# A change to a kernel

A Trainium2 kernel in raw Bass. Each change is traced through the code before it is run; then its result is given, and at the end why.

## The kernel

This version passes the check below. Parts that the changes do not touch are left out, as marked.

~~~python
from contextlib import ExitStack
import concourse.bass as bass
from concourse import mybir
F32 = mybir.dt.float32
BF16 = mybir.dt.bfloat16
U32 = mybir.dt.uint32
I32 = mybir.dt.int32
ALU = mybir.AluOpType
ACT = mybir.ActivationFunctionType
AX_X = mybir.AxisListType.X
P = 128
EPS = 1e-5
# ... lines 13 to 16 left out
        self.s, self.first_batch, self.causal, self.own_k, self.stream = s, first_batch, causal, own_k, stream
        self.wq, self.wk, self.wv, self.bq, self.bk, self.bv = wq, wk, wv, bq, bk, bv
        self.hw, self.hb, self.n = hw, hb, n
def wait(eng, sem, value):
    if isinstance(value, int) and value <= 0:
        return
    eng.wait_ge(sem, value)
def adaln_block(nc, x_in, params, Wv, bv, Wo, bo, ln1_w, ln1_b, ln2_w, ln2_b, wq, wk, wv, wo, bq, bk, bv2, bo2,
                gate_w, gate_b, e_w1, e_b1, e_w2, e_b2, c_in, wmod, out):
    NB, S, D = x_in.shape
    H = params.shape[0]
    HD = D // H
    TC = S // P
    E = gate_w.shape[2]
    FF = e_w1.shape[3]
    FC = FF // P
    L = gate_w.shape[0]
    HG = 4
    G = H // HG
    PAIRS = H // 2
    STEPS = G * TC
    UNITS = STEPS * HG
    LAG = 8
# ... lines 40 to 49 left out
    STACK_DMAS = 2
    SHIFT_DMAS = 4
    with ExitStack() as ctx:
# ... lines 53 to 59 left out
        yr = sb("yr", [P, NB * S])
# ... lines 61 to 69 left out
        NROW = 12 + 2 * E * FC + 1 + L
        rows = sb("rows", [NROW, P])
        cols = sb("cols", [P, NROW])
        cols_regrouped = sb("cols_regrouped", [P, NROW])
        LN1W, LN1B, LN2W, LN2B, BQ, BK, B1, BV = 0, 2, 4, 6, 8, 10, 12, NROW - 1 - L
        bias_row = sb("bias_row", [P, 1 + L, P])
        gate_bias = sb("gate_bias", [P, L, E])
        gate_sb = sb("gate_sb", [P, L, E])
# ... lines 78 to 85 left out
        w1_sb = sb("w1_sb", [P, E, FF])
# ... lines 87 to 93 left out
        modB = sb("modB", [P, NB, 4, P])
        stats = sb("stats", [P, TC, 6])
        mean_var = sb("mean_var", [P, TC, 2])
        var_eps = sb("var_eps", [P, TC])
        rstd = sb("rstd", [P, TC])
        xn = sb("xn", [P, TC, P])
        hT = sb("hT", [P, S])
# ... lines 101 to 104 left out
        stacks = sb("stacks", [P, 6, PAIRS, S], BF16)
        Qs = [[stacks[:, 2 * n + a] for a in range(2)] for n in range(2)]
        Ks = [stacks[:, 4 + n] for n in range(2)]
# ... lines 108 to 131 left out
        y_sb = sb("y_sb", [P, TC, P])
        yT = sb("yT", [P, S])
        bias_gated = sb("bias_gated", [P, P])
        stats2 = sb("stats2", [P, TC, 6])
        mean_var2 = sb("mean_var2", [P, TC, 2])
        var_eps2 = sb("var_eps2", [P, TC])
        rstd2 = sb("rstd2", [P, TC])
# ... lines 139 to 167 left out
        banks = [psum(f"bank{n}") for n in range(8)]
        AV = banks[5]
        MA, MB = banks[6], banks[7]
        HB = banks[0:4]
        YB = banks[4:6]
        EARLY_LOADS = 16 * (2 + HD + 9)
        LATE_LOADS = 16 * (1 + 2 * L + 6)
        DVE_SILU = 2 * len(Vt) + 2 + 3
        DVE_CONDT = DVE_SILU + 4
        DVE_MODCOL = DVE_CONDT + 4
        DVE_MODROW = DVE_MODCOL + 10
        DVE_WEIGHTS = DVE_MODROW + 4
        ACT_MODB = 3 + NB
        s_ld = sem("early_loaded")
        s_late = sem("late_loaded")
# ... lines 183 to 188 left out
        s_dve0 = sem("dve_setup_chain")
        s_pe0 = sem("pe_setup")
        s_act0 = sem("act_setup")
# ... lines 192 to 202 left out
        outer = Phase(attention_names("o", ("wo_gated", "bias_gated", "stats2_done", "tail_chain", "tail_normed",
                                                       "tail_scaled", "tail_done", "mv2_chain")), first_batch=0, causal=False, own_k=False, stream=xr,
                      wq=tril_block[:, :], wk=None, wv=w_outer[:, 0, :], bq=None, bk=None, bv=cols[:, BV:BV + 1],
                      hw=None, hb=None, n=None)
        layer_sems = attention_names("l")
        layer = [Phase(layer_sems, first_batch=n * NB, causal=True, own_k=True, stream=yr,
                       wq=wq_sb[:, n, :], wk=wk_sb[:, n, :], wv=wv_sb[:, n, :],
                       bq=cols_regrouped[:, BQ + n:BQ + n + 1], bk=cols_regrouped[:, BK + n:BK + n + 1], bv=cols[:, BV + 1 + n:BV + 2 + n],
                       hw=cols[:, LN1W + n:LN1W + n + 1], hb=cols[:, LN1B + n:LN1B + n + 1], n=n) for n in range(2)]
        tok = {n: sem(f"t_{n}") for n in (
            "stats_done", "mv_chain", "rstd_chain", "xn_ready", "xT_ready", "hT_ready", "logits_ready", "logits_copied",
            "gap_ready", "gap_exp", "gate_chain", "combine_ready", "combine_T", "combineT_copied", "b2_ready",
            "b2_added", "hidden", "gelu_done", "expert_out", "accumulated")}
# ... lines 216 to 223 left out
        def tokens(stream, b, c=None):
            if c is None:
                return stream[:, bass.ds(b * S, S)].rearrange("p (c d) -> p c d", c=TC)
            return stream[:, bass.ds(b * S + c * P, P)]
        def batches(eng, ph, body):
# ... lines 229 to 235 left out
        def second_pass(i, q, prev, cur, k, lag):
            if k < lag:
                return i - 1, 1 - q, k + STEPS - lag, prev
            return i, q, k - lag, cur
        def first_banks(ph):
            return 3
        def bank_q(ph, v):
# ... lines 243 to 248 stand in the diff
            return weigh_lag(ph) - LAG
        def first_chunk(ph, k):
            return TC - 1 - k % TC if ph.causal else k % TC
        def first_width(ph, c):
            return (c + 1) * P if ph.causal else S
        def second_low(ph, c):
            return c * P if ph.causal else 0
        block = ctx.enter_context(nc.Block())
        @block.sync
        def _(sp):
# ... lines 259 to 310 left out
            def spill_q(ph, b):
                spill(ph, b, q_parts, q_dram, Q_RUNS, ph.s["q_split"], ph.s["q_spilled"])
            def spill_k(ph, b):
                if ph.own_k:
                    spill(ph, b, k_parts, k_dram, K_RUNS, ph.s["k_split"], ph.s["k_spilled"])
                else:
                    spill(ph, b, q_parts, k_dram, K_RUNS, ph.s["q_split"], ph.s["k_spilled"])
            def stack_q(ph, b, q):
                stack(ph, b, Qs[q], q_dram, ph.s["q_spilled"], ph.s["q_stacked"])
            def stack_k(ph, b, q):
                stack(ph, b, [Ks[q]] * 2, k_dram, ph.s["k_spilled"], ph.s["k_stacked"])
            def shift_rows(ph, b, q, g):
                sp.wait_ge(ph.s["shift_copied"], b * G + g + 1)
                sp.sem_inc(s_own_sp, 1)
# ... lines 325 to 356 stand in the diff
                    n = j * NSLOT + slot
                    sp.sem_inc(s_own_sp, 1)
                    e = sp.value_load(seq_idx[0:1, bass.ds(n, 1)], min_val=0, max_val=E - 1)
                    wait(sp, seq["accumulated"], n - NSLOT + 1)
                    sp.wait_ge(seq["picked"], 1)
# ... lines 362 to 372 left out
        def _(pool):
            chain = [0]
            def link(ins):
                chain[0] += 1
                ins.then_inc(s_pool0, 1)
                pool.wait_ge(s_pool0, chain[0])
# ... lines 379 to 430 left out
            def attention(ph):
                s = ph.s
                def prep(b, piece):
                    if piece == 1:
                        wait(pool, s["xT_ready"], b)
                    normalise(piece, xn[:, :, :], tokens(ph.stream, b - ph.first_batch), mean_var, s["stats_done"],
                              s["rstd_chain"], s["xn_ready"], var_eps, rstd, b)
# ... lines 438 to 450 left out
                def gate_wo(b):
                    wait(pool, s["out_proj"], b)
                    pool.tensor_tensor(wo_gated[:, :].unsqueeze(1), w_outer[:, 1, :].unsqueeze(1),
                                       modB[:, bass.ds(b, 1), 0, :], ALU.mult).then_inc(s["wo_gated"], 1)
                def tail(b):
# ... lines 456 to 463 left out
                    pool.tensor_tensor(t, t, modB[:, bass.ds(b, 1), 1, :].to_broadcast([P, TC, P]), ALU.add)\
                        .then_inc(s["tail_done"], 1)
                def split_q(b, piece):
                    split(piece, q_f, q_parts, s["qf_ready"], s["q_copied"], s["q_split_chain"], s["q_split"], b)
                def split_k(b, piece):
                    split(piece, k_f, k_parts, s["kf_ready"], s["k_copied"], s["k_split_chain"], s["k_split"], b)
                def mask(b, step):
                    wait(pool, s["exp_done"], b * UNITS + (step + 1) * HG)
# ... lines 472 to 515 stand in the diff
            tok_prep(0)
            tok_gap(0)
# ... lines 518 to 525 stand in the diff
            wait(pool, seq["rstd_chain"], 1)
            pool.tensor_tensor(rstd_all[:, :], ve_all[:, :], minus_half[:, :], ALU.pow).then_inc(seq["rstd_ready"], 1)
            wait(pool, seq["gap_ready"], 1)
            pool.tensor_tensor(gap_exp[0:NB, 0:1], e_const[0:NB, 0:1], gap[0:NB, 0:1], ALU.pow).then_inc(seq["gap_exp"], 1)
            def finish(b):
                wait(pool, seq["accumulated"], b * 2 + 2)
# ... lines 532 to 545 left out
        def _(act):
# ... lines 547 to 551 left out
            def attention(ph):
# ... lines 553 to 571 left out
                def copy_q(b):
                    done = [(s["q_stacked"], 16 * STACK_DMAS)] + ([] if ph.own_k else [(s["k_stacked"], 16 * STACK_DMAS)])
                    copy_proj(b, MA, q_f, q_parts, ph.bq, s["q_proj"], s["qf_ready"], s["q_copied"], s["q_split"], done)
                def copy_k(b):
                    copy_proj(b, MB, k_f, k_parts, ph.bk, s["k_proj"], s["kf_ready"], s["k_copied"], s["k_split"],
                              [(s["k_stacked"], 16 * STACK_DMAS)])
                def exp(b, step, n):
                    u = step * HG + n
                    act.wait_ge(s["scores_k"], b * UNITS + u + 1)
                    wait(act, s["av_done"], b * STEPS + step + 1 - (TC if ph.causal else 2))
                    w = S - second_low(ph, step % TC)
                    act.activation(probs(ph, step)[:, n, :], bank_k(ph, u)[:, 0:w], ACT.Exp, scale=SCALE).then_inc(s["exp_done"], 1)
                def copy_av(b, g):
                    act.wait_ge(s["av_done"], b * STEPS + TC * (g + 1))
                    wait(act, s["heads_sel"], b * G + g - 1)
                    act.activation(av_sb[g % 2][:, :], AV[:, :], ACT.Copy).then_inc(s["av_copied"], 1)
                def copy_v(b, q):
                    act.wait_ge(s["v_proj"], b + 1)
                    wait(act, s["av_done"], (b - 1) * STEPS)
                    act.activation(Vt[q][:, :, :, 0:HD].rearrange("p c h d -> p (c h) d"),
                                   MA[:, :].rearrange("p (n d) -> p n d", d=HD), ACT.Copy).then_inc(s["v_ready"], 1)
# ... lines 593 to 642 stand in the diff
                        if f == 0:
                            wait(act, tok["expert_out"], b * E + e - 1)
                        act.activation(hid[e % 2][:, f, :], HB[f][:, :], ACT.Gelu,
                                       bias=cols[:, B1 + u:B1 + u + 1]).then_inc(tok["gelu_done"], 1)
            tok_hT(0)
            tok_experts(0)
            tok_hT(1)
# ... lines 650 to 658 stand in the diff
                act.activation(hT_all[:, b * S:(b + 1) * S], (MA, MB)[b % 2][:, :], ACT.Identity, bias=cols[:, LN2B + 1:LN2B + 2],
                               scale=cols[:, LN2W + 1:LN2W + 2], accum_out=hsum[:, b:b + 1]).then_inc(seq["hT_ready"], 1)
            def seq_experts(j):
                for slot in range(NSLOT):
# ... lines 663 to 665 left out
                    for f in range(FC):
                        act.wait_ge(seq["hidden"], n * FC + f + 1)
                        act.activation(hid[slot % 2][:, f, :], HB[f][:, :], ACT.Gelu,
                                       bias=b1_slot[slot][:, f:f + 1]).then_inc(seq["gelu_done"], 1)
# ... lines 670 to 673 left out
        def _(dve):
            chain = [0]
            def link(ins):
                chain[0] += 1
                ins.then_inc(s_dve0, 1)
                dve.wait_ge(s_dve0, chain[0])
# ... lines 680 to 742 left out
            def attention(ph):
                s = ph.s
                def stats_of(b):
                    if ph is outer:
                        dve.wait_ge(s_x, 16 * (NB - 1))
                    wait(dve, s["xn_ready"], b)
                    statistics(ph.stream, b - ph.first_batch, stats, mean_var, s["mv_chain"], s["stats_done"], b)
# ... lines 750 to 773 left out
                def copy_shift(b, g):
                    dve.wait_ge(s["max_T"], b * G + g + 1)
                    wait(dve, rows_shifted(ph, g), (b * (G // 2) + g // 2) * (16 * SHIFT_DMAS))
                    dve.tensor_copy(shift[g % 2][:, :], MA[:, :].bitcast(BF16)[0:2 * HG, 0:S]).then_inc(s["shift_copied"], 1)
                def normalise_heads(b, g):
# ... lines 779 to 784 left out
                    dve.tensor_tensor(y_sb[:, :, 32 * g:32 * g + 32].rearrange("p c (h d) -> p c h d", d=HD),
                                      m[:, :, 0:32].rearrange("p c (h d) -> p c h d", d=HD),
                                      recip[:, :, :].unsqueeze(3).to_broadcast([P, TC, HG, HD]), ALU.mult)\
                        .then_inc(s["y_ready"], 1)
                def residual(b):
                    dve.wait_ge(s["out_proj"], b + 1)
                    dve.wait_ge(s["bias_added"], b + 1)
                    t = tokens(ph.stream, b - ph.first_batch)
                    dve.tensor_tensor(t, MA[:, :].rearrange("p (c d) -> p c d", c=TC), t, ALU.add)\
                        .then_inc(s["residual_done"], 1)
                def tail_stats(b):
# ... lines 796 to 831 stand in the diff
                for c in range(nc_):
                    dve.max(t8[0:rows_, c, :], lg[0:rows_, c, :]).then_inc(s_chain, 1)
                settled(s_chain, n0 + nc_)
                for c in range(nc_):
# ... lines 836 to 842 stand in the diff
                lg = logits[:, :, :]
                dve.tensor_tensor(lg, MB[:, 0:TC * E].rearrange("p (c e) -> p c e", c=TC),
# ... lines 845 to 849 left out
            def tok_gate_b(b):
                s_, n = tok["gate_chain"], [b * GC + 2 * TC]
                def step(ins):
# ... lines 853 to 874 left out
                dve.tensor_copy(combineT[:, :], MA[0:E, :]).then_inc(tok["combineT_copied"], 1)
# ... lines 876 to 879 left out
                dve.tensor_tensor(t, MB[:, :].rearrange("p (c d) -> p c d", c=TC), t, ALU.add).then_inc(tok["b2_added"], 1)
            def tok_accumulate(b, e):
                dve.wait_ge(tok["expert_out"], b * E + e + 1)
                if e > 0:
                    dve.wait_ge(tok["accumulated"], b * E + e)
                if e == 3:
                    dve.wait_ge(tok["b2_added"], b + 1)
                for c in range(TC):
                    t = tokens(yr, b, c)
# ... lines 889 to 895 stand in the diff
                tok_combineT(i)
                for e in range(1, E):
                    tok_accumulate(i, e - 1)
                    if e == 1 and nxt:
# ... lines 900 to 905 stand in the diff
            tok_gate_a(0)
# ... lines 907 to 916 stand in the diff
            dve.wait_ge(seq["mv_chain"], NB * TC)
# ... lines 918 to 920 left out
            for b in range(NB):
                wait(dve, seq["xT_ready"], b - 1)
                for c in range(TC):
                    n = b * TC + c
                    ins = dve.tensor_scalar(seq_xn[b % 2][:, c, :], yr[:, n * P:(n + 1) * P], mv_all[:, n, 0:1],
# ... lines 926 to 974 left out
        def _(pe):
# ... lines 976 to 987 left out
            for m in range(2):
                ins = pe.matmul(MA[:, 384 + m * NB:384 + (m + 1) * NB], wmod_sb[:, m * P:(m + 1) * P], condT[:, :],
# ... lines 990 to 992 left out
            def spread_modulation():
                pe.wait_ge(s_dve0, DVE_MODROW)
                for b in range(NB):
                    if b >= 4:
                        pe.wait_ge(s_act0, ACT_MODB - NB + b - 3)
                    pe.matmul(banks[1 + b % 4][:, :], batch_row[:, b, :], mod_row[:, :, :].rearrange("b a d -> b (a d)"),
                              start=True, stop=True).then_inc(s_pe0, 1)
                pe.wait_ge(s_act0, ACT_MODB)
                pe.wait_ge(s_dve0, DVE_WEIGHTS)
                pe.wait_ge(s_late, LATE_LOADS)
            def transposed(bank, src, chunks=TC, rows_=P):
# ... lines 1004 to 1014 stand in the diff
                    for c in range(TC):
                        ins = pe.transpose(MA[:, :].bitcast(BF16)[0:2 * HG, c * P:(c + 1) * P],
                                           shift_tok[g % 2][:, c, :, :].rearrange("p a h -> p (a h)"), identb[:, :])
                    ins.then_inc(s["max_T"], 1)
                    freed["A"] = (s["shift_copied"], b * G + g + 1)
                def normed_T(b):
                    take("B")
                    pe.wait_ge(s["xn_ready"], b + 1)
                    transposed(MB, xn).then_inc(s["xT_ready"], 1)
                    freed["B"] = (s["hT_ready"], b + 1)
                def project_q(b):
                    take("A")
                    pe.wait_ge(s["hT_ready"], b + 1)
                    pe.matmul(MA[:, :], ph.wq, hT[:, :], start=True, stop=True).then_inc(s["q_proj"], 1)
                    freed["A"] = (s["q_copied"], b + 1)
                def project_k(b):
                    take("B")
                    pe.wait_ge(s["hT_ready"], b + 1)
                    pe.matmul(MB[:, :], ph.wk, hT[:, :], start=True, stop=True).then_inc(s["k_proj"], 1)
                    freed["B"] = (s["k_copied"], b + 1)
                def project_v(b):
# ... lines 1036 to 1049 left out
                def heads_T(b):
                    take("B")
                    pe.wait_ge(s["y_ready"], b * G + G)
                    transposed(MB, y_sb).then_inc(s["yT_done"], 1)
                    freed["B"] = (s["yT_copied"], b + 1)
# ... lines 1055 to 1076 left out
                def second(b, q, step, n):
# ... lines 1078 to 1085 left out
                def weigh(b, q, step):
# ... lines 1087 to 1089 left out
                    if ph.causal:
                        pe.wait_ge(s["masked"], b * STEPS + step + 1)
                    if step == 0:
                        pe.wait_ge(s["v_ready"], b + 1)
                    if c == 0:
                        wait(pe, s["av_copied"], b * G + g)
                    for n in range(HG):
# ... lines 1097 to 1164 stand in the diff
                for f in range(FC):
                    wait(pe, sems["gelu_done"], n * FC + f - FC + 1)
                    pe.matmul(HB[f][:, :], w1[:, f * P:(f + 1) * P], x, start=True, stop=True).then_inc(sems["hidden"], 1)
            def expert_down(sems, n, par, w2):
                pe.wait_ge(sems["gelu_done"], n * FC + FC)
                wait(pe, sems["accumulated"], n - 1)
                for c in range(TC):
                    for f in range(FC):
# ... lines 1173 to 1183 stand in the diff
                    if e == 2:
                        pe.wait_ge(tok["combineT_copied"], i + 1)
                        pe.wait_ge(tok["logits_copied"], i + 1)
                        for c in range(TC):
                            ins = pe.matmul(MB[:, c * P:(c + 1) * P], combineT[:, c * P:(c + 1) * P], b2_sb[:, :],
                                            start=True, stop=True)
# ... lines 1190 to 1195 stand in the diff
                        expert_down(tok, i * E - 1, (E - 1) % 2, w2_sb[:, E - 1, :, :])
                if nxt:
                    tok_logits(i + 1)
            tok_normed_T(0)
            tok_logits(0)
# ... lines 1201 to 1210 stand in the diff
                wait(pe, seq["hT_ready"], b - 1)
                transposed((MA, MB)[b % 2], seq_xn[b % 2]).then_inc(seq["xT_ready"], 1)
            pe.wait_ge(seq["hT_ready"], NB)
            pe.matmul(MA[0:NB, 0:E], hsum[:, :], gate_sb[:, 1, :], start=True, stop=True).then_inc(seq["logits_ready"], 1)
            pe.wait_ge(seq["both_ready"], 2)
            pe.matmul(MB[:, 0:4 * NB], ones8[:, :], seq_both[:, :, :, :].rearrange("p m b k -> p (m b k)"),
# ... lines 1217 to 1251 left out
~~~

## The check

Each version is built for the chip and then run in the instruction-level simulator with its race detector on. The run must end, and the outputs must be finite and agree with the reference within bounds. A version can fail by a data race, a semaphore race, a deadlock, NaN or inf, wrong values, a read of memory that it has not written, or a refusal by the build. The simulator fills memory that was never written with NaN and refuses most reads of bytes that still belong to an earlier tile.

## Change 1, to the kernel above

~~~diff
--- before.py
+++ after.py
@@ -243,6 +243,10 @@
             return banks[v % first_banks(ph)]
         def bank_k(ph, u):
             return banks[first_banks(ph) + u % (5 - first_banks(ph))]
+        def handed_over(eng, ph, b, *counts):
+            if ph is layer[0] and isinstance(b, int) and b == 0:
+                for name, count in counts:
+                    eng.wait_ge(outer.s[name], count)
         def weigh_lag(ph):
             return LAG + 2 if ph.causal else LAG + 1
         def select_step(ph):
@@ -325,32 +329,47 @@
                 for n in range(HG):
                     sp.dma_start(Qs[q][n % 2][SHIFT_ROW:SHIFT_ROW + 2, 2 * g + n // 2, :], shift[g % 2][n::HG, :]).then_inc(rows_shifted(ph, g), 16)
             def attention(ph):
-                n = ph.first_batch
-                spill_q(ph, n)
-                spill_k(ph, n)
-                stack_q(ph, n, 0)
-                stack_k(ph, n, 0)
-                def body(i, q, prev, cur, nxt):
-                    if prev:
-                        shift_rows(ph, i - 1, 1 - q, 3)
-                    if cur:
-                        shift_rows(ph, i, q, 0)
-                    if nxt:
-                        spill_q(ph, i + 1)
-                    if cur:
-                        shift_rows(ph, i, q, 1)
-                    if nxt:
-                        spill_k(ph, i + 1)
-                    if nxt:
-                        stack_q(ph, i + 1, 1 - q)
-                    if cur:
-                        shift_rows(ph, i, q, 2)
-                    if nxt:
-                        stack_k(ph, i + 1, 1 - q)
-                batches(sp, ph, body)
-            attention(outer)
-            attention(layer[0])
-            attention(layer[1])
+                def ready(piece, b, q):
+                    if piece == "spill_q":
+                        spill_q(ph, b)
+                    if piece == "spill_k":
+                        spill_k(ph, b)
+                    if piece == "stack_q":
+                        handed_over(sp, ph, b, ("scores_k", (NB - 1) * UNITS))
+                        stack_q(ph, b, q)
+                    if piece == "stack_k":
+                        stack_k(ph, b, q)
+                def run(follow=None):
+                    def next_ready(piece, i, q, cur, nxt):
+                        if nxt:
+                            ready(piece, i + 1, 1 - q)
+                        elif cur and follow:
+                            follow(piece)
+                    def body(i, q, prev, cur, nxt):
+                        if prev:
+                            shift_rows(ph, i - 1, 1 - q, 3)
+                        if cur:
+                            shift_rows(ph, i, q, 0)
+                        next_ready("spill_q", i, q, cur, nxt)
+                        if cur:
+                            shift_rows(ph, i, q, 1)
+                        next_ready("spill_k", i, q, cur, nxt)
+                        next_ready("stack_q", i, q, cur, nxt)
+                        if cur:
+                            shift_rows(ph, i, q, 2)
+                        next_ready("stack_k", i, q, cur, nxt)
+                    batches(sp, ph, body)
+                return ready, run
+            ready_outer, run_outer = attention(outer)
+            ready0, run0 = attention(layer[0])
+            ready1, run1 = attention(layer[1])
+            for piece in ("spill_q", "spill_k", "stack_q", "stack_k"):
+                ready_outer(piece, 0, 0)
+            run_outer(lambda piece: ready0(piece, 0, 0))
+            run0()
+            for piece in ("spill_q", "spill_k", "stack_q", "stack_k"):
+                ready1(piece, NB, 0)
+            run1()
             sp.wait_ge(seq["picked"], 1)
             def fill_slots(j):
                 for slot in range(NSLOT):
@@ -472,44 +491,59 @@
                     block_ = probs(ph, step)[:, :, 0:P]
                     pool.affine_select(out=block_, in_=block_, compare_op=ALU.is_ge, fill=0.0, base=0,
                                        pattern=[[0, HG], [1, P]], channel_multiplier=-1).then_inc(s["masked"], 1)
-                for piece in range(3):
-                    prep(ph.first_batch, piece)
-                for piece in range(3):
-                    split_q(ph.first_batch, piece)
-                for piece in range(3 if ph.own_k else 0):
-                    split_k(ph.first_batch, piece)
-                if ph is outer:
-                    link(pool.memset(stacks[:, 2:4], 0.0))
-                    link(pool.memset(Ks[1][:], 1.0))
-                    pool.wait_ge(s_act0, ACT_MODB)
-                    pool.wait_ge(s_late, LATE_LOADS)
-                def body(i, q, prev, cur, nxt):
-                    for k in range(STEPS):
-                        b, _, step, on = second_pass(i, q, prev, cur, k, LAG)
-                        if on and ph.causal:
-                            mask(b, step)
-                        if k < 3 and nxt:
-                            prep(i + 1, k)
-                        if k == 3 and cur:
-                            bias(i, q)
-                        if 5 <= k < 8 and nxt:
-                            split_q(i + 1, k - 5)
-                        if 8 <= k < 11 and nxt and ph.own_k:
-                            split_k(i + 1, k - 8)
-                    if prev and ph is outer:
-                        tail(i - 1)
-                    if cur and ph is outer:
-                        gate_wo(i)
-                batches(pool, ph, body)
-            attention(outer)
+                def ready(piece, b, q):
+                    what, n = piece
+                    if what == "xn":
+                        handed_over(pool, ph, b, ("xT_ready", NB))
+                        prep(b, n)
+                    if what == "q":
+                        split_q(b, n)
+                    if what == "k" and ph.own_k:
+                        split_k(b, n)
+                def run(follow=None):
+                    def next_ready(piece, i, q, cur, nxt):
+                        if nxt:
+                            ready(piece, i + 1, 1 - q)
+                        elif cur and follow:
+                            follow(piece)
+                    def body(i, q, prev, cur, nxt):
+                        for k in range(STEPS):
+                            b, _, step, on = second_pass(i, q, prev, cur, k, LAG)
+                            if on and ph.causal:
+                                mask(b, step)
+                            if k < 3:
+                                next_ready(("xn", k), i, q, cur, nxt)
+                            if k == 3 and cur:
+                                bias(i, q)
+                            if 5 <= k < 8:
+                                next_ready(("q", k - 5), i, q, cur, nxt)
+                            if 8 <= k < 11:
+                                next_ready(("k", k - 8), i, q, cur, nxt)
+                        if prev and ph is outer:
+                            tail(i - 1)
+                        if cur and ph is outer:
+                            gate_wo(i)
+                    batches(pool, ph, body)
+                return ready, run
+            READY = [(what, n) for what in ("xn", "q", "k") for n in range(3)]
+            ready_outer, run_outer = attention(outer)
+            ready0, run0 = attention(layer[0])
+            ready1, run1 = attention(layer[1])
+            for piece in READY:
+                ready_outer(piece, 0, 0)
+            link(pool.memset(stacks[:, 2:4], 0.0))
+            link(pool.memset(Ks[1][:], 1.0))
+            pool.wait_ge(s_act0, ACT_MODB)
+            pool.wait_ge(s_late, LATE_LOADS)
+            run_outer(lambda piece: ready0(piece, 0, 0))
             wait(pool, outer.s["residual_done"], NB)
-            attention(layer[0])
+            run0()
             wait(pool, layer[0].s["residual_done"], NB)
             def tok_prep(b):
                 wait(pool, tok["xT_ready"], b)
                 for piece in range(3):
-                    normalise(piece, xn[:, :, :], tokens(yr, b), mean_var, tok["stats_done"], tok["rstd_chain"],
-                              tok["xn_ready"], var_eps, rstd, b)
+                    normalise(piece, y_sb[:, :, :], tokens(yr, b), mean_var2, tok["stats_done"], tok["rstd_chain"],
+                              tok["xn_ready"], var_eps2, rstd2, b)
             def tok_gap(b):
                 wait(pool, tok["gap_ready"], b + 1)
                 pool.tensor_tensor(gap_exp[:, :], e_const[:, :], gap[:, :], ALU.pow).then_inc(tok["gap_exp"], 1)
@@ -518,8 +552,10 @@
             with pool.Fori(0, NB - 1) as i:
                 tok_prep(i + 1)
                 tok_gap(i + 1)
+            for piece in READY:
+                ready1(piece, NB, 0)
             wait(pool, tok["accumulated"], NB * E)
-            attention(layer[1])
+            run1()
             wait(pool, layer[1].s["residual_done"], 2 * NB)
             wait(pool, seq["aggregated"], NB * TC)
             pool.tensor_scalar(ve_all[:, :], mv_all[:, :, 1], EPS, None, ALU.add).then_inc(seq["rstd_chain"], 1)
@@ -593,50 +629,76 @@
                 def copy_yT(b):
                     act.wait_ge(s["yT_done"], b + 1)
                     act.activation(yT[:, :], MB[:, :], ACT.Identity, bias=ph.bv).then_inc(s["yT_copied"], 1)
-                if ph is outer:
-                    act.wait_ge(s_dve0, DVE_MODCOL)
-                copy_hT(ph.first_batch)
-                copy_q(ph.first_batch)
-                if ph.own_k:
-                    copy_k(ph.first_batch)
-                copy_v(ph.first_batch, 0)
-                if ph is outer:
-                    for b in range(NB):
-                        act.wait_ge(s_pe0, 8 + b)
-                        act.activation(modB[:, b, :, :].rearrange("p a d -> p (a d)"), banks[1 + b % 4][:, :], ACT.Copy)\
-                            .then_inc(s_act0, 1)
                 sel = select_step(ph)
-                def body(i, q, prev, cur, nxt):
-                    for k in range(STEPS):
-                        b, _, step, on = second_pass(i, q, prev, cur, k, LAG)
-                        if on:
-                            for n in range(HG):
-                                exp(b, step, n)
-                        b, _, step, on = second_pass(i, q, prev, cur, k, weigh_lag(ph))
-                        if on and step % TC == TC - 1:
-                            copy_av(b, step // TC)
-                        if k == 3 and nxt:
-                            copy_hT(i + 1)
-                        if k == 4 and nxt:
-                            copy_q(i + 1)
-                        if k == 5 and nxt and ph.own_k:
-                            copy_k(i + 1)
-                        if k == weigh_lag(ph) and nxt:
-                            copy_v(i + 1, 1 - q)
-                        if k == LAG + sel + 1 and prev:
-                            copy_yT(i - 1)
-                batches(act, ph, body)
-            attention(outer)
+                def ready(piece, b, q):
+                    if piece == "hT":
+                        handed_over(act, ph, b, ("v_proj", NB))
+                        copy_hT(b)
+                    if piece == "q":
+                        handed_over(act, ph, b, ("q_split", NB), ("q_stacked", NB * 16 * STACK_DMAS),
+                                    ("k_stacked", NB * 16 * STACK_DMAS))
+                        copy_q(b)
+                    if piece == "k" and ph.own_k:
+                        copy_k(b)
+                    if piece == "v":
+                        handed_over(act, ph, b, ("av_done", (NB - 1) * STEPS))
+                        copy_v(b, q)
+                def run(follow=None):
+                    def next_ready(piece, i, q, cur, nxt):
+                        if nxt:
+                            ready(piece, i + 1, 1 - q)
+                        elif cur and follow:
+                            follow(piece)
+                    def body(i, q, prev, cur, nxt):
+                        for k in range(STEPS):
+                            b, _, step, on = second_pass(i, q, prev, cur, k, LAG)
+                            if on:
+                                for n in range(HG):
+                                    exp(b, step, n)
+                            b, _, step, on = second_pass(i, q, prev, cur, k, weigh_lag(ph))
+                            if on and step % TC == TC - 1:
+                                copy_av(b, step // TC)
+                            if k == 3:
+                                next_ready("hT", i, q, cur, nxt)
+                            if k == 4:
+                                next_ready("q", i, q, cur, nxt)
+                            if k == 5:
+                                next_ready("k", i, q, cur, nxt)
+                            if k == weigh_lag(ph):
+                                next_ready("v", i, q, cur, nxt)
+                            if k == LAG + sel + 1 and prev:
+                                copy_yT(i - 1)
+                    batches(act, ph, body)
+                return ready, run
+            READY = ("hT", "q", "k", "v")
+            ready_outer, run_outer = attention(outer)
+            ready0, run0 = attention(layer[0])
+            ready1, run1 = attention(layer[1])
+            act.wait_ge(s_dve0, DVE_MODCOL)
+            for piece in READY:
+                ready_outer(piece, 0, 0)
+            for b in range(NB):
+                act.wait_ge(s_pe0, 8 + b)
+                act.activation(modB[:, b, :, :].rearrange("p a d -> p (a d)"), banks[1 + b % 4][:, :], ACT.Copy)\
+                    .then_inc(s_act0, 1)
+            run_outer(lambda piece: ready0(piece, 0, 0))
             act.wait_ge(outer.s["residual_done"], NB)
-            attention(layer[0])
+            run0()
             act.wait_ge(layer[0].s["residual_done"], NB)
             def tok_hT(b):
                 act.wait_ge(tok["xT_ready"], b + 1)
                 wait(act, tok["hidden"], b * E * FC)
-                act.activation(hT[:, :], MA[:, :], ACT.Identity, bias=cols[:, LN2B:LN2B + 1],
+                act.activation(yT[:, :], MA[:, :], ACT.Identity, bias=cols[:, LN2B:LN2B + 1],
                                scale=cols[:, LN2W:LN2W + 1]).then_inc(tok["hT_ready"], 1)
-            def tok_experts(b):
+            def tok_experts(b, follow=None):
                 for e in range(E):
+                    if follow and e == 5:
+                        follow("hT")
+                    if follow and e == 6:
+                        follow("q")
+                        follow("k")
+                    if follow and e == 7:
+                        follow("v")
                     for f in range(FC):
                         u = e * FC + f
                         act.wait_ge(tok["hidden"], b * (E * FC) + u + 1)
@@ -650,9 +712,9 @@
             with act.Fori(1, NB - 1) as i:
                 tok_experts(i)
                 tok_hT(i + 1)
-            tok_experts(NB - 1)
+            tok_experts(NB - 1, lambda piece: ready1(piece, NB, 0))
             act.wait_ge(tok["accumulated"], NB * E)
-            attention(layer[1])
+            run1()
             act.wait_ge(layer[1].s["residual_done"], 2 * NB)
             for b in range(NB):
                 act.wait_ge(seq["xT_ready"], b + 1)
@@ -796,36 +858,47 @@
                     dve.wait_ge(s["residual_done"], b + 1)
                     wait(dve, s["tail_done"], b + 1)
                     statistics(xr, b, stats2, mean_var2, s["mv2_chain"], s["stats2_done"], b)
-                if ph is not outer:
-                    stats_of(ph.first_batch)
                 sel = select_step(ph)
-                def body(i, q, prev, cur, nxt):
-                    for k in range(STEPS):
-                        if k == 0 and prev:
-                            split_max(i - 1, G - 1)
-                        elif k and k % TC == 0 and cur:
-                            split_max(i, k // TC - 1)
-                        for n in range(HG):
-                            if cur:
-                                maxima(i, k, n)
-                            if n == 1 and k == 0 and prev:
-                                copy_shift(i - 1, G - 1)
-                            elif n == 1 and k and k % TC == 0 and cur:
-                                copy_shift(i, k // TC - 1)
-                        if k == 0 and nxt:
-                            stats_of(i + 1)
-                        if prev and k % TC == sel and k <= sel + 2 * TC:
-                            normalise_heads(i - 1, k // TC + 1)
-                        if k == LAG + sel + 2 and prev:
-                            residual(i - 1)
-                        if k == LAG + sel + 3 and prev and ph is outer:
-                            tail_stats(i - 1)
-                        if k == sel + LAG + TC and cur:
-                            normalise_heads(i, 0)
-                batches(dve, ph, body)
-            attention(outer)
+                def ready(piece, b, q):
+                    handed_over(dve, ph, b, ("xn_ready", NB), ("tail_done", 2))
+                    stats_of(b)
+                def run(follow=None):
+                    def next_ready(piece, i, q, cur, nxt):
+                        if nxt:
+                            ready(piece, i + 1, 1 - q)
+                        elif cur and follow:
+                            follow(piece)
+                    def body(i, q, prev, cur, nxt):
+                        for k in range(STEPS):
+                            if k == 0 and prev:
+                                split_max(i - 1, G - 1)
+                            elif k and k % TC == 0 and cur:
+                                split_max(i, k // TC - 1)
+                            for n in range(HG):
+                                if cur:
+                                    maxima(i, k, n)
+                                if n == 1 and k == 0 and prev:
+                                    copy_shift(i - 1, G - 1)
+                                elif n == 1 and k and k % TC == 0 and cur:
+                                    copy_shift(i, k // TC - 1)
+                            if k == 0:
+                                next_ready("stats", i, q, cur, nxt)
+                            if prev and k % TC == sel and k <= sel + 2 * TC:
+                                normalise_heads(i - 1, k // TC + 1)
+                            if k == LAG + sel + 2 and prev:
+                                residual(i - 1)
+                            if k == LAG + sel + 3 and prev and ph is outer:
+                                tail_stats(i - 1)
+                            if k == sel + LAG + TC and cur:
+                                normalise_heads(i, 0)
+                    batches(dve, ph, body)
+                return ready, run
+            _, run_outer = attention(outer)
+            ready0, run0 = attention(layer[0])
+            ready1, run1 = attention(layer[1])
+            run_outer(lambda piece: ready0(piece, 0, 0))
             dve.wait_ge(outer.s["tail_done"], NB + 1)
-            attention(layer[0])
+            run0()
             dve.wait_ge(layer[0].s["residual_done"], NB)
             def top_two(lg, t8, ti, tif, gp, s_chain, n0, rows_, nc_):
                 dve.sem_inc(s_own_dve, 1)
@@ -836,7 +909,7 @@
                     dve.max_index(ti[0:rows_, c, :], t8[0:rows_, c, :], lg[0:rows_, c, :]).then_inc(s_chain, 1)
             def tok_stats(b):
                 wait(dve, tok["xn_ready"], b)
-                statistics(yr, b, stats, mean_var, tok["mv_chain"], tok["stats_done"], b)
+                statistics(yr, b, stats2, mean_var2, tok["mv_chain"], tok["stats_done"], b)
             GC = 2 * TC + 8
             def tok_gate_a(b):
                 dve.wait_ge(tok["logits_ready"], b + 1)
@@ -889,7 +962,7 @@
                     ins = dve.scalar_tensor_tensor(t, YB[e % 2][:, c * P:(c + 1) * P], combine[:, c, e:e + 1], t,
                                                    ALU.mult, ALU.add)
                 ins.then_inc(tok["accumulated"], 1)
-            def tok_body(i, prev, nxt):
+            def tok_body(i, prev, nxt, follow=None):
                 if prev:
                     tok_accumulate(i - 1, E - 1)
                 tok_gate_b(i)
@@ -900,6 +973,9 @@
                         tok_stats(i + 1)
                     if e == 3:
                         tok_b2(i)
+                    if e == 2 and follow:
+                        dve.wait_ge(tok["accumulated"], E)
+                        follow("stats")
                 if nxt:
                     tok_gate_a(i + 1)
             tok_stats(0)
@@ -907,10 +983,10 @@
             tok_body(0, False, True)
             with dve.Fori(1, NB - 1) as i:
                 tok_body(i, True, True)
-            tok_body(NB - 1, True, False)
+            tok_body(NB - 1, True, False, lambda piece: ready1(piece, NB, 0))
             tok_accumulate(NB - 1, E - 1)
             dve.wait_ge(tok["accumulated"], NB * E)
-            attention(layer[1])
+            run1()
             dve.wait_ge(layer[1].s["residual_done"], 2 * NB)
             for n in range(NB * TC):
                 dve.bn_stats(stats_all[:, n, :], yr[:, n * P:(n + 1) * P]).then_inc(seq["mv_chain"], 1)
@@ -1004,11 +1080,11 @@
                 for c in range(chunks):
                     ins = pe.transpose(bank[0:rows_, c * P:(c + 1) * P], src[:, c, :], ident[:, :])
                 return ins
+            freed = {"A": (s_dve0, DVE_MODCOL), "B": (s_act0, 3)}
+            def take(bank):
+                wait(pe, *freed[bank])
             def attention(ph):
                 s = ph.s
-                freed = {}
-                def take(bank):
-                    wait(pe, *freed[bank])
                 def max_T(b, g):
                     take("A")
                     pe.wait_ge(s["shift_split"], b * G + g + 1)
@@ -1097,68 +1173,80 @@
                         ins = pe.matmul(AV[32 * n:32 * n + 32, lo:S], Vt[q][:, c, g * HG + n, :],
                                         probs(ph, step)[:, n, :], start=(c == 0), stop=(c == TC - 1))
                     ins.then_inc(s["av_done"], 1)
-                if ph is outer:
-                    freed["A"], freed["B"] = (s_dve0, DVE_MODCOL), (s_act0, 3)
-                else:
-                    freed["A"] = freed["B"] = (None, 0)
-                normed_T(ph.first_batch)
-                project_q(ph.first_batch)
-                if ph.own_k:
-                    project_k(ph.first_batch)
-                project_v(ph.first_batch)
-                if ph is outer:
-                    spread_modulation()
                 sel = select_step(ph)
-                def body(i, q, prev, cur, nxt):
-                    if prev:
-                        freed["A"] = (s["shift_copied"], (i - 1) * G + G - 1)
-                        freed["B"] = (s["y_ready"], (i - 1) * G + 1)
-                    for k in range(STEPS):
-                        b2, q2, step2, on2 = second_pass(i, q, prev, cur, k, LAG)
-                        b3, q3, step3, on3 = second_pass(i, q, prev, cur, k, weigh_lag(ph))
-                        for n in range(HG):
-                            if on2:
-                                second(b2, q2, step2, n)
-                            if cur:
-                                first(i, q, k, n)
-                            if n == 1:
-                                if on3:
-                                    weigh(b3, q3, step3)
-                                if k == 0 and prev:
-                                    max_T(i - 1, G - 1)
-                                elif k and k % TC == 0 and cur:
-                                    max_T(i, k // TC - 1)
-                        if k == 3 and nxt:
-                            normed_T(i + 1)
-                        if k == 4 and nxt:
-                            project_q(i + 1)
-                        if prev and k % TC == sel and k <= sel + 2 * TC:
-                            select_heads(i - 1, k // TC + 1)
-                        if k == 5 and nxt and ph.own_k:
-                            project_k(i + 1)
-                        if k == weigh_lag(ph) and nxt:
-                            project_v(i + 1)
-                        if k == LAG + sel + 1 and prev:
-                            heads_T(i - 1)
-                        if k == LAG + sel + 2 and prev:
-                            project_out(i - 1, 1 - q)
-                        if k == sel + LAG + TC and cur:
-                            select_heads(i, 0)
-                batches(pe, ph, body)
-            attention(outer)
+                def ready(piece, b, q):
+                    if piece == "xT":
+                        normed_T(b)
+                    if piece == "q":
+                        project_q(b)
+                    if piece == "k" and ph.own_k:
+                        project_k(b)
+                    if piece == "v":
+                        project_v(b)
+                def run(follow=None):
+                    def next_ready(piece, i, q, cur, nxt):
+                        if nxt:
+                            ready(piece, i + 1, 1 - q)
+                        elif cur and follow:
+                            follow(piece)
+                    def body(i, q, prev, cur, nxt):
+                        if prev:
+                            freed["A"] = (s["shift_copied"], (i - 1) * G + G - 1)
+                            freed["B"] = (s["y_ready"], (i - 1) * G + 1)
+                        for k in range(STEPS):
+                            b2, q2, step2, on2 = second_pass(i, q, prev, cur, k, LAG)
+                            b3, q3, step3, on3 = second_pass(i, q, prev, cur, k, weigh_lag(ph))
+                            for n in range(HG):
+                                if on2:
+                                    second(b2, q2, step2, n)
+                                if cur:
+                                    first(i, q, k, n)
+                                if n == 1:
+                                    if on3:
+                                        weigh(b3, q3, step3)
+                                    if k == 0 and prev:
+                                        max_T(i - 1, G - 1)
+                                    elif k and k % TC == 0 and cur:
+                                        max_T(i, k // TC - 1)
+                            if k == 3:
+                                next_ready("xT", i, q, cur, nxt)
+                            if k == 4:
+                                next_ready("q", i, q, cur, nxt)
+                            if prev and k % TC == sel and k <= sel + 2 * TC:
+                                select_heads(i - 1, k // TC + 1)
+                            if k == 5:
+                                next_ready("k", i, q, cur, nxt)
+                            if k == weigh_lag(ph):
+                                next_ready("v", i, q, cur, nxt)
+                            if k == LAG + sel + 1 and prev:
+                                heads_T(i - 1)
+                            if k == LAG + sel + 2 and prev:
+                                project_out(i - 1, 1 - q)
+                            if k == sel + LAG + TC and cur:
+                                select_heads(i, 0)
+                    batches(pe, ph, body)
+                return ready, run
+            READY = ("xT", "q", "k", "v")
+            ready_outer, run_outer = attention(outer)
+            ready0, run0 = attention(layer[0])
+            ready1, run1 = attention(layer[1])
+            for piece in READY:
+                ready_outer(piece, 0, 0)
+            spread_modulation()
+            run_outer(lambda piece: ready0(piece, 0, 0))
             pe.wait_ge(outer.s["residual_done"], NB)
-            attention(layer[0])
+            run0()
             pe.wait_ge(layer[0].s["residual_done"], NB)
             pe.wait_ge(s_w, 32)
             def tok_normed_T(b):
                 pe.wait_ge(tok["xn_ready"], b + 1)
                 wait(pe, tok["combineT_copied"], b)
-                transposed(MA, xn).then_inc(tok["xT_ready"], 1)
+                transposed(MA, y_sb).then_inc(tok["xT_ready"], 1)
             def tok_logits(b):
                 pe.wait_ge(tok["hT_ready"], b + 1)
                 wait(pe, tok["b2_added"], b)
                 for c in range(TC):
-                    ins = pe.matmul(MB[:, c * E:(c + 1) * E], hT[:, c * P:(c + 1) * P], gate_sb[:, 0, :],
+                    ins = pe.matmul(MB[:, c * E:(c + 1) * E], yT[:, c * P:(c + 1) * P], gate_sb[:, 0, :],
                                     start=True, stop=True)
                 ins.then_inc(tok["logits_ready"], 1)
             def expert_up(sems, n, w1, x):
@@ -1173,11 +1261,11 @@
                         ins = pe.matmul(YB[par][:, c * P:(c + 1) * P], hid[par][:, f, c * P:(c + 1) * P], w2[:, f, :],
                                         start=(f == 0), stop=(f == FC - 1))
                 ins.then_inc(sems["expert_out"], 1)
-            def tok_body(i, prev, nxt):
+            def tok_body(i, prev, nxt, follow=None):
                 for e in range(E):
                     if e == 0:
                         pe.wait_ge(tok["hT_ready"], i + 1)
-                    expert_up(tok, i * E + e, w1_sb[:, e, :], hT[:, :])
+                    expert_up(tok, i * E + e, w1_sb[:, e, :], yT[:, :])
                     if e == 1:
                         pe.wait_ge(tok["combine_ready"], i + 1)
                         transposed(MA, combine, rows_=E).then_inc(tok["combine_T"], 1)
@@ -1190,6 +1278,14 @@
                         ins.then_inc(tok["b2_ready"], 1)
                     if e == E - 1 and nxt:
                         tok_normed_T(i + 1)
+                    if e == 4 and follow:
+                        freed["A"], freed["B"] = (tok["combineT_copied"], NB), (tok["b2_added"], NB)
+                        follow("xT")
+                    if e == 5 and follow:
+                        follow("q")
+                        follow("k")
+                    if e == 6 and follow:
+                        follow("v")
                     if e:
                         expert_down(tok, i * E + e - 1, (e - 1) % 2, w2_sb[:, e - 1, :, :])
                     elif prev:
@@ -1201,10 +1297,10 @@
             tok_body(0, False, True)
             with pe.Fori(1, NB - 1) as i:
                 tok_body(i, True, True)
-            tok_body(NB - 1, True, False)
+            tok_body(NB - 1, True, False, lambda piece: ready1(piece, NB, 0))
             expert_down(tok, NB * E - 1, (E - 1) % 2, w2_sb[:, E - 1, :, :])
             pe.wait_ge(tok["accumulated"], NB * E)
-            attention(layer[1])
+            run1()
             pe.wait_ge(layer[1].s["residual_done"], 2 * NB)
             for b in range(NB):
                 pe.wait_ge(seq["xn_ready"], b + 1)
~~~

### Trace

1. The hunks, in order.
- New helper `handed_over`: extra waits on `outer.s` counts, only for `layer[0]` with integer `b == 0`.
- SP: each `attention` splits into `ready` (spill/stack) and `run`. Layer 0's pieces for batch 0 go into outer's last batch; layer 1's stay between `run0()` and `run1()`.
- Pool: same split for `prep`, `split_q`, `split_k`. Token stage moves from `xn, mean_var, var_eps, rstd` to `y_sb, mean_var2, var_eps2, rstd2`. Layer 1's pieces go before the wait for `accumulated`.
- ACT: same split for hT, q, k, v; `tok_hT` writes `yT`; `tok_experts` takes `follow` at e = 5, 6, 7.
- DVE: same split for `stats_of`; `tok_stats` uses `stats2`/`mean_var2`; `follow` at e = 2.
- PE: `freed` and `take` become shared by all phases; token stage reads `y_sb` and `yT`; `follow` at e = 4, 5, 6.

2. When does `follow` fire? `elif cur and follow` needs `nxt` false and `cur` true, which is i = NB-1. The draining body has `cur` false. The body of `batches` is left out, but its arguments keep their meaning from the old code. `spread_modulation` tests `b >= 4`, which suggests NB is above 4; its value and parity are not printed.

3. DVE, layer 0 stats, at k = 0 of outer body NB-1. Is `yr` batch 0 written? The wait is `("tail_done", 2)`. The old end wait is `NB + 1` and `tail_stats(b)` waits for `b+1`, so one count precedes the tails and 2 means `tail(0)` is done. Pool runs `tail(0)` at the end of body 1, before body NB-1 whenever NB ≥ 3, so no cycle forms. `mean_var` was last read by outer's normalise, covered by `("xn_ready", NB)`; outer's `prep(NB-1)` ran in body NB-2. Later outer tails use `stats2` and `mean_var2`, so the early `mean_var` survives.

4. Pool, `xn`. It is overwritten after `("xT_ready", NB)`, when PE has transposed outer's last batch. Pool's reads of `yr` and `mean_var` follow layer `stats_done`, after DVE's waits. `tail(NB-2)` comes after these pieces: could Pool be stuck before it while others need it? `tail_stats(NB-2)` at k = 12 waits for `tail_done` NB-1, which is `tail(NB-3)`, from body NB-2. `project_out(NB-2)` at k = 11 needs `gate_wo(NB-2)`, also from body NB-2. No cycle.

5. ACT, hT at k = 3. `("v_proj", NB)` says outer's `project_v(NB-1)`, the last projection placed on hT, is done, so `hT` is free.
q at k = 4: `q_f` and `q_parts` are reused. Outer spills its K from `q_parts` too; `q_stacked` and `k_stacked` at `NB*16*STACK_DMAS` cover both stacks and hence their spills. These are full DMA totals: the Trainium skill says only the full increment means all data landed. SP issues those stacks in body NB-2, so they do not wait on the current step.
v at k = `weigh_lag(outer)` = 9: `Vt[0]` is overwritten. Batch NB-2's step 15 is weighed at k = 8, reaching `av_done` (NB-1)*STEPS, exactly the wait. That presumes q = 0 is not batch NB-1's slot, i.e. NB even; the double-slot scheme is set in left-out lines.

6. SP. `stack_q` into `Qs[0]` waits for `scores_k` (NB-1)*UNITS, the end of batch NB-2's second pass, reached at k = 7 of body NB-1. `stack_k` follows on the same queue, so its issue is behind that wait. Is `q_dram` overwritten early? `spill_q` waits for layer `q_split`, which needs `q_copied`, which came after ACT's waits on outer's stacks. `k_dram` is covered through `k_split`, since `copy_k` is queued behind the same ACT waits. SP blocks on layer `k_split` before `shift_rows(NB-1, 2)`; Pool issues that split at k = 8 to 10, while group 2's maxima are due at k = 12, so no loop closes.

7. PE banks in outer body NB-1, where `sel` = 1. New: `project_k` runs in an outer body. At k = 5 `select_heads(i-1, 2)` precedes it. If selection uses MB, as `freed["B"] = (s["y_ready"], ...)` suggests, `take("B")` waits for DVE's `normalise_heads` at k = 5. At k = 5 DVE needs only PE's `first` and selection, both issued earlier. ACT waits at k = 5 on `k_proj` after its `copy_av` at k = 4, which feeds the selection. No cycle.

8. Does the reset under `if prev` in the draining body discard a layer entry? It sets A to `shift_copied` (NB-1)*G+G-1 and B to `y_ready` (NB-1)*G+1. The last A user in body NB-1 is `max_T(i, G-2)` at k = 12, with just that count; the last B user is `select_heads(i, 0)` at k = 13, likewise. `project_v` at k = 9 lies earlier, and each later `take` waited behind it. The reset discards nothing. After the drain, PE waits for outer `residual_done` before `run0()`.

9. Late weights: layer 0 now reads `wq_sb` and `cols_regrouped` sooner. PE passed `LATE_LOADS` and `DVE_WEIGHTS` in `spread_modulation()`, before `run_outer`; ACT gets there through PE's layer `xT_ready`. Ordered.

10. Token buffers. `y_sb`, `yT`, `mean_var2` are [P, TC, P], [P, S], [P, TC, 2], the shapes of the ones they replace. Pool, ACT and PE start the stage after `layer[0].s["residual_done"]` NB, past `heads_T` and `project_out`. `run1()` waits on `accumulated` NB*E on ACT and DVE before writing `yT` or `y_sb`, and the token reads precede that count. Within the stage `tok_prep` waits for `xT_ready`, `tok_hT` for `hidden`, unchanged. This renaming leaves `xn`, `hT`, `mean_var` free for layer 1.

11. Layer 1 pieces in the last token batch. DVE at e = 2 waits for `accumulated` ≥ E, batch 0 complete, long past. PE at e = 4 sets B to `b2_added` NB and A to `combineT_copied` NB, the last MB and MA readers. DVE's `tok_b2` at e = 3 needs `expert_out` of expert 2, produced at PE's e = 3, so `xT` can go.
PE e = 5: `expert_up(5)`, q, k. ACT does hT before its expert-5 activations, having finished expert 4, so q's `hT_ready` arrives.
ACT e = 6: q and k after gelu 5; PE has issued both. PE e = 6: `expert_up(6)`, then v, whose bank is freed by ACT's copy of q. ACT e = 7: v after gelu 6.
The `expert_out` wait for gelu 6 is met by `expert_down(4)`, which PE issues at e = 5 after q and k. That closes if E reaches 8; E is not printed, and `dve.max` into `t8` is consistent with it.

12. `handed_over` does nothing for layer 1, b = NB. Its semaphores are shared with layer 0, so `xn_ready`, `xT_ready` and `av_done` waits built on b are nonzero and cover layer 0. Experts use banks 0 to 5, the new pieces 6 and 7, so bank collisions do not arise.

13. Weighing. The riskiest access is layer 0's early write of `q_parts`, shared by outer's Q and K spills, and of `Qs[0]`; the waits `("k_stacked", NB * 16 * STACK_DMAS)` and `("scores_k", (NB - 1) * UNITS)` close them. The `freed` reset matches the last bank users, and no wait cycle was found. Residual doubt lies in left-out `batches`, `stack` and `split`. The forecast is that the version passes.

Verdict before the run: it passes the check (chance of passing: 82 in 100).

### Result

The version passed the check.

## Why change 1 passed

A near version deadlocked:

~~~text
DeadlockException: Deadlock detected!
simulate(): machine quiescent with 17 timeline(s) still parked — deadlock:
  Core 0: PL waits for DVE, DVE waits for PE, PE waits for PL.
  The program has branches, so an instruction said to be still to come may never run.
  Core 0: PL is stuck at I-1948 (TensorScalarPtr, kernel.py:431): l_stats_done (Sem165) is 8 and must be >= 9. DVE I-9885 (BNStatsAggregate, kernel.py:756) would add 1, but comes 15 instructions after I-9867, where DVE is stuck; 3 more instructions would add to it.
  Core 0: DVE is stuck at I-9867 (Even
~~~

From that version to this one:

~~~diff
--- before.py
+++ after.py
@@ -974,5 +974,5 @@
                     if e == 3:
                         tok_b2(i)
-                    if e == 4 and follow:
+                    if e == 2 and follow:
                         dve.wait_ge(tok["accumulated"], E)
                         follow("stats")
~~~

The tightest place is where DVE places layer 1's statistics in the last token batch. PE runs `follow("xT")` at e = 4, before its own `expert_down(tok, i * E + e - 1, ...)` for expert 3. `normed_T` waits for `xn_ready` from Pool, and Pool's `prep` waits for `stats_done` from DVE. DVE must therefore reach `follow("stats")` without needing expert 3.

With `if e == 2 and follow:` DVE has passed only `tok_accumulate(i, 1)`. That needs `expert_down` of expert 1, which PE issues at its own e = 2. `b2_added`, taken for bank B, needs expert 2, issued at e = 3. Both precede `xT`.

The near version has `if e == 4`. There `tok_accumulate(i, 3)` comes first on DVE's queue and waits for `expert_out` of expert 3, which PE issues only after `xT`. The message shows that ring: "PL waits for DVE, DVE waits for PE, PE waits for PL", with `l_stats_done` at 8 and needing 9, layer 1's first batch. DVE's wait is cut off in the message; it is likely `expert_out`.

The rule comes from the code: each queue stalls at its first unmet wait, so every wait ahead of a producer must be met without its consumer.

On a chip. No chip run of this version is shown, and a pass in the simulator leaves that open.

The trace in hindsight. The outcome was right, but the decisive ring was only half traced. Step 11 checked `tok_b2` against `expert_down` ahead of `xT`, and the expert 4 order on ACT. It never followed `xn_ready` through Pool to DVE's e = 2, where `tok_accumulate(i, 1)` stands ahead of the statistics. Step 13 ranked other accesses as riskiest.

Step 12 is false: "av_done waits built on b are nonzero and cover layer 0". At b = NB, `copy_v` waits for `(b - 1) * STEPS`, which stops at batch NB-2; ACT's `layer[0].s["residual_done"]` wait covers the rest.

The message's 8 and 9 fit NB = 8, even as step 5 presumed. Steps 2, 3, 5, 7 and 8 leaned on left-out lines; the pass agrees with them in the simulator only.

To carry over. When work for a next phase is inserted into another phase's per-engine loops, follow each inserted wait through every engine back to its producer. Check that no wait queued ahead of that producer needs an instruction the waiting engine issues later.
